# A change to a kernel

A Trainium2 kernel in raw Bass. Each change is traced through the code before it is run; then its result is given, and at the end why.

## The inputs

The reference program's inputs, by name, type and shape:

~~~text
L0_attn_hidden_states: float32 [32, 256, 128]
L0_attn_rel_pos: float32 [1]
L0_attn_Wq: float32 [128, 128]
L0_attn_Wk: float32 [128, 128]
L0_attn_Wv: float32 [128, 128]
L0_attn_Wo: float32 [128, 128]
L0_ffn_w_router: float32 [16, 128]
L0_ffn_gate_up_proj: float32 [16, 128, 512]
L0_ffn_down_proj: float32 [16, 256, 128]
L0_ffn_w_gate: float32 [256, 128]
L0_ffn_w_up: float32 [256, 128]
L0_ffn_w_down: float32 [128, 256]
L1_attn_Wq: float32 [128, 128]
L1_attn_bq: float32 [128]
L1_attn_Wk: float32 [128, 128]
L1_attn_bk: float32 [128]
L1_attn_Wv: float32 [128, 128]
L1_attn_bv: float32 [128]
L1_attn_Wo: float32 [128, 128]
L1_attn_bo: float32 [128]
L1_ffn_attention_mask: float32 [4, 1, 512, 512]
L1_ffn_position_ids: int32 [4, 512]
L1_ffn_router_w: float32 [128, 1]
L1_ffn_router_b: float32 [1]
L1_ffn_wq: float32 [128, 128]
L1_ffn_wk: float32 [128, 128]
L1_ffn_wv: float32 [128, 128]
L1_ffn_wo: float32 [128, 128]
L1_ffn_w1: float32 [128, 512]
L1_ffn_w2: float32 [512, 128]
L1_ffn_ln1: float32 [128]
L1_ffn_ln2: float32 [128]
~~~

## The kernel

This version passes the check below. Parts that the changes do not touch are left out, as marked.

~~~python
from contextlib import ExitStack
import numpy as np
import concourse.bass as bass
from concourse import mybir
F32 = mybir.dt.float32
BF16 = mybir.dt.bfloat16
I32 = mybir.dt.int32
U32 = mybir.dt.uint32
ALU = mybir.AluOpType
ACT = mybir.ActivationFunctionType
AX = mybir.AxisListType
P = 128
B, S, D = 32, 256, 128
TPS = S // P
NT = B * TPS
# ... lines 16 to 26 left out
EARLY = B - 4
# ... lines 28 to 35 left out
def pipeline(engine, steps, n, first, turns=2):
# ... lines 37 to 48 left out
    for it in range(n, n + 1 + max(lag for _, lag in steps)):
# ... lines 50 to 72 left out
def retention_phase(nc, w, keep):
    with Memory(nc) as m:
        x_sb, h2_all, h2T_all, logits_all = keep["x"], keep["h2"], keep["h2T"], keep["logits"]
        ident = keep["ident"]
# ... lines 77 to 164 left out
        FIRST_LOADS = ((ident, "ident"), (wq, "r_wq"), (wk, "r_wk"), (wv, "r_wv"), (q_scale, "q_scale"), (k_decay, "k_decay"))
# ... lines 166 to 170 left out
        def _(sp):
# ... lines 172 to 192 left out
        def _(pool):
# ... lines 194 to 234 left out
        def _(dve):
# ... lines 236 to 313 left out
        def _(act):
# ... lines 315 to 365 left out
        def _(pe):
            pe.wait_ge(loaded, LOADED)
            def transpose_h(s, p, r):
# ... lines 369 to 371 left out
                for t in range(TPS):
                    ins = nc.tensor.transpose(ps_turns[:, 0, t * P:(t + 1) * P], h[:, p, t], ident[:])
# ... lines 374 to 426 left out
            def transpose_h2(s, p, r):
# ... lines 428 to 430 left out
                for t in range(TPS):
                    ins = nc.tensor.transpose(ps_tail[:, t * P:(t + 1) * P], h2[:, p, t], ident[:])
# ... lines 433 to 441 left out
def constants():
# ... lines 443 to 452 left out
    return {"decay": f(decay), "q_decay": f(q_decay), "k_decay": f(k_decay), "own_head": f(own), "q_scale": f(q_scale),
            "ident": f(np.eye(P))}
# ... lines 455 to 471 left out
def mixture_phase(nc, w, keep, block, holder):
    with Memory(nc, holder) as m:
        x_sb, h2_all, h2T_all, logits = keep["x"], keep["h2"], keep["h2T"], keep["logits"]
        ident, w_up = keep["ident"], keep["expert_up"]
        sorted_in, y_rows, ids = keep["sorted_in"], keep["y_rows"], keep["ids"]
        tables_of = keep["tables"]
        before, rank, tile_no = tables_of["before"], tables_of["rank"], tables_of["tile_no"]
# ... lines 479 to 508 left out
        bank = [banks[:, i] for i in range(8)]
# ... lines 510 to 543 left out
        def _(sp):
            sp.dma_start(w_down[:], w["ed"]).then_inc(down_loaded, 16)
            for name, to in keep["late"].items():
# ... lines 547 to 560 left out
            sp.wait_ge(late_loaded, 16 * len(keep["late"]))
        @block.gpsimd
        def _(pool):
# ... lines 564 to 587 left out
        def _(dve):
# ... lines 589 to 593 left out
            late = slice(EARLY * TPS, NT)
            LATE_TILES = NT - EARLY * TPS
            over_experts = lambda a: a[:, late].unsqueeze(2).to_broadcast([P, LATE_TILES, NE])
            over_tiles = lambda a: a[:].unsqueeze(1).to_broadcast([P, LATE_TILES, NE])
            nc.vector.tensor_reduce(best[:, late], logits[:, late], AX.X, ALU.max).then_inc(best_done, 1)
            dve.wait_ge(best_done, 1)
            chained(nc.vector.tensor_tensor(work[:, late], logits[:, late], over_experts(best), ALU.is_equal))
            chained(nc.vector.tensor_tensor(work[:, late], work[:, late], over_tiles(rank), ALU.mult))
            chained(nc.vector.tensor_reduce(first[:, late], work[:, late], AX.X, ALU.max))
            nc.vector.tensor_tensor(chosen[:, late], over_tiles(rank), over_experts(first),
# ... lines 604 to 683 left out
        def _(act):
# ... lines 685 to 715 left out
        def _(pe):
# ... lines 717 to 756 left out
            def read_experts(first):
                pairs = range(first, min(first + RING, NX // PAIR))
                _, values = nc.values_load_multi_w_load_instructions(
# ... lines 760 to 769 left out
            def transpose_xe(t, p, r):
                after(pe, xe_loaded[p], 16 * (r + 1))
                after(pe, xeT_copied, t - 1)
                for j in range(PAIR):
                    ins = nc.tensor.transpose(bank[6 + p % 2][:, j * P:(j + 1) * P], xe[:, p, j, 0:D], ident[:])
# ... lines 775 to 782 left out
            def transpose_hidden(t, p, r):
# ... lines 784 to 787 left out
                for j in range(PAIR):
                    for f in range(EB):
                        ins = nc.tensor.transpose(bank[4][:, (j * EB + f) * P:(j * EB + f + 1) * P],
                                                  hidden_e[:, p % 2, j, f * P:(f + 1) * P], ident[:])
# ... lines 792 to 819 left out
UNIT = 4
# ... lines 821 to 828 left out
SLOT_OF = {(kind, j): slot for kind, j, _, slot in UNITS}
# ... lines 830 to 833 left out
def attention_phase(nc, w, keep, out, block, holder):
    with Memory(nc, holder) as m:
        x_sb, given = keep["x"], keep["h2"]
        ident = keep["ident"]
        y_loaded = keep["y_loaded"]
        late = keep["late"]
        wq, wk, wv, wo = late["a_wq"], late["a_wk"], late["a_wv"], late["a_wo"]
        bq, bk, bv, bo, router = late["a_bq"], late["a_bk"], late["a_bv"], late["a_bo"], late["d_rw"]
# ... lines 842 to 859 left out
        part_dram = nc.dram_tensor("part_dram", (2, HALVES, SLOTS, AD, HH, S), BF16, kind="Internal").ap()
# ... lines 861 to 882 left out
        slots = [m.psum(f"a_slot{i}", [P, UNIT, S]) for i in range(3)]
# ... lines 884 to 908 left out
        m_filled = m.sem("a_m_filled")
        m_read = m.sem("a_m_read")
# ... lines 911 to 941 left out
        def _(sp):
# ... lines 943 to 955 left out
            def store_parts(s, p, r):
                slots = lambda half, first, end: part_dram[p, half, first:end].rearrange("a d h s -> (d h) a s")
                rows = lambda half: part[half * HH * AD:(half + 1) * HH * AD, p].rearrange("r w a s -> r (w a) s")
                after(sp, part_step, 8 * s + 4)
                for half in range(HALVES):
                    after(sp, filled[p][half], twice(8 * FILLS, r))
                    sp.dma_start(slots(half, 2 * PARTS, SLOTS), rows(half)[:, PARTS:2 * PARTS - 1]
                                 ).then_inc(part_stored[p][half], 16)
                after(sp, part_step, 8 * (s + 1))
                for half in range(HALVES):
                    sp.dma_start(slots(half, 0, 2 * PARTS), rows(half)).then_inc(part_stored[p][half], 16)
# ... lines 967 to 996 left out
        def _(pool):
# ... lines 998 to 1089 left out
        def _(dve):
# ... lines 1091 to 1093 left out
            nc.vector.tensor_copy(ident_b[:], ident[:])
# ... lines 1095 to 1123 left out
            def maximum(j):
                half, t, g = j // 4, j % 4 // 2, j % 2
                def step(s, p, r):
# ... lines 1127 to 1129 left out
                    nc.vector.tensor_reduce(neg_max[:, p, half, t, g * UNIT:(g + 1) * UNIT], slots[SLOT_OF["m", j]][:],
# ... lines 1131 to 1147 left out
                                        ).then_inc(y_added, 1)
            def y_is_added(s, p, r):
                after(dve, y_added, s + 1)
            def stats3_of(s, p, r):
                for t in range(TPS):
                    nc.vector.bn_stats(stats3[:, p, t], x_sb[:, s * TPS + t, :]).then_inc(stats3_part, 1)
            def settle3(s, p, r):
                after(dve, stats3_part, TPS * (s + 1))
            def moments3(s, p, r):
                for t in range(TPS):
                    ins = nc.vector.bn_aggr(mv3[:, p, t], stats3[:, p, t])
                ins.then_inc(stats3_done, 1)
            def add_up(s, p, r):
                after(dve, product_done, s + 1)
                nc.vector.tensor_reduce(w_tok[:, bass.ds(s * TPS, TPS)], product[:, p], AX.X, ALU.add).then_inc(w_done, 1)
            pipeline(dve, [(given_added, 0), (maximum(0), 4), (add_up, 9), (add_y, 7), (maximum(1), 4),
                           (maximum(2), 4), (moments3, 8), (stats_of, 0), (y_is_added, 7), (maximum(3), 4),
                           (normalise, 6), (maximum(4), 4), (moments, 1), (stats3_of, 7), (maximum(5), 4),
                           (settle3, 7), (maximum(6), 4), (settle, 0), (moments_early, 0), (maximum(7), 4),
                           (preset_v_pad, 2)], B, B)
        @block.scalar
        def _(act):
            act.wait_ge(y_loaded[0], 16)
            act.wait_ge(weights_ready, 1)
            nc.scalar.preload_act_table(ACT.Exp)
            def copy_hT(s, p, r):
                after(act, hT_done, s + 1)
                after(act, v_done, s - 1)
                nc.scalar.copy(hT[:, p], ps_misc[:, 0:S]).then_inc(hT_copied, 1)
            def copy_v(s, p, r):
                after(act, v_done, s + 1)
                after(act, v_padded, s - 1)
                nc.scalar.copy(v_tok[:, p], ps_misc[:, 0:S].rearrange("p (t d) -> p t d", t=TPS)).then_inc(v_copied, 1)
            def norm(s, p, r):
                after(act, shift_done, s + 1)
                after(act, hT_done, s - 1)
                for t in range(TPS):
                    ins = nc.scalar.activation(h[:, p, t], x_sb[:, s * TPS + t, :], ACT.Identity,
                                               bias=shift[:, p, t:t + 1], scale=rstd[:, p, t:t + 1])
                ins.then_inc(h_done, 1)
            def copy_qk(s, p, r):
                after(act, qk_done, s + 1)
                after(act, part_step, 8 * (s - 1))
                nc.scalar.activation(qk[:, p, 0], ps_misc[:, 0:S], ACT.Identity, bias=bq_scaled[:], scale=SCALE)
                nc.scalar.activation(qk[:, p, 1], ps_misc[:, S:], ACT.Identity, bias=bk[:]).then_inc(qk_copied, 1)
            def copy_maxT(half):
                def step(s, p, r):
                    after(act, maxT_done, HALVES * s + half + 1)
                    after(act, max_in[1 - p][half], 16 * (r + p))
                    nc.scalar.copy(max_T[:, half], ps_misc[:].bitcast(BF16)[0:PARTS * HH, 0:S]).then_inc(maxT_copied, 1)
                return step
            def exponential(j):
                def step(s, p, r):
                    after(act, e_filled, M_UNITS * s + j + 1)
                    after(act, o_done, AG * s + j // 2 - 1)
                    nc.scalar.activation(pT[:, j % PT_RING], slots[SLOT_OF["e", j]][:], ACT.Exp).then_inc(e_read, 1)
                return step
            def copy_o(half):
                def step(s, p, r):
                    after(act, o_done, AG * s + 2 * half + 2)
                    after(act, otok_done, s)
                    nc.scalar.copy(oT_pad[:, half], ps_o[:, half]).then_inc(o_copied, 1)
                return step
            def copy_oT(s, p, r):
                after(act, oT_done, s + 1)
                after(act, y_done, s - 1)
                nc.scalar.copy(oT[:, p], ps_misc[:, 0:S]).then_inc(oT_copied, 1)
            def norm3(s, p, r):
                after(act, shift3_done, s + 1)
                for t in range(TPS):
                    ins = nc.scalar.activation(given[:, s * TPS + t, 0:D], x_sb[:, s * TPS + t, :], ACT.Identity,
                                               bias=shift3[:, p, t:t + 1], scale=rstd3[:, p, t:t + 1])
                ins.then_inc(h3_done, 1)
            pipeline(act, [(copy_qk, 1), (exponential(4), 4), (copy_maxT(0), 3), (copy_o(0), 4),
                           (exponential(5), 4), (exponential(6), 4), (copy_v, 1), (exponential(7), 4),
                           (copy_oT, 5), (exponential(0), 3), (norm, 0), (copy_maxT(1), 3), (exponential(1), 3),
                           (copy_o(1), 4), (copy_hT, 0), (exponential(2), 3), (exponential(3), 3),
                           (norm3, 6)], B, B)
        @block.tensor
        def _(pe):
# ... lines 1228 to 1233 stand in the diff
                found = set()
                for back in range(1, 2 * M_UNITS + 1):
                    other, i, other_lag, other_slot = UNITS[(at - back) % (2 * M_UNITS)]
                    if other_slot != slot or other in found or found and not isinstance(s, int):
                        continue
                    found.add(other)
                    s_other = s + lag - other_lag - (1 if back > at else 0)
                    after_most(pe, m_read if other == "m" else e_read, M_UNITS * s_other + i + 1, ALL_M)
# ... lines 1242 to 1247 stand in the diff
                    for q in range(UNIT):
                        head = g * UNIT + q
                        ins = nc.tensor.matmul(slots[SLOT_OF["m", j]][:, q],
                                               q_stack[0:QK_ROWS, p, half, head, t * P:(t + 1) * P],
                                               k_stack[0:QK_ROWS, p, half, head], start=True, stop=True)
                    ins.then_inc(m_filled, 1)
                return step
            def for_exponential(j):
                half, g, t = j // 4, j % 4 // 2, j % 2
                def step(s, p, r):
                    if j == 0 and isinstance(s, int) and s == 0:
                        pe.wait_ge(ones_in, 16 * 2 * HALVES)
                    if j % 4 == 0:
                        after(pe, max_in[p][half], 16 * (r + 1))
                    free_slot("e", j, s)
                    for q in range(UNIT):
                        head = g * UNIT + q
                        ins = nc.tensor.matmul(slots[SLOT_OF["e", j]][:, q],
                                               k_stack[0:EXP_ROWS, p, half, head, t * P:(t + 1) * P],
                                               q_stack[0:EXP_ROWS, p, half, head], start=True, stop=True)
                    ins.then_inc(e_filled, 1)
                return step
            def values(g):
                def step(s, p, r):
                    if g == 0:
                        after(pe, v_padded, s + 1)
                    if g % 2 == 0:
                        after(pe, o_copied, HALVES * s + g // 2)
                    after(pe, e_read, M_UNITS * s + 2 * g + 2)
                    for t in range(TPS):
                        for q in range(UNIT):
                            ins = nc.tensor.matmul(ps_o[q * APAD:(q + 1) * APAD, g // 2], v_pad[:, p, t, g * UNIT + q],
                                                   pT[:, (2 * g + t) % PT_RING, q], start=g % 2 == 0 and t == 0,
                                                   stop=g % 2 == 1 and t == TPS - 1, skip_group_check=True)
                    ins.then_inc(o_done, 1)
                return step
            TURNS = (("v", 2, v_copied, 1, 0), ("oT", 6, oT_copied, 1, 0), ("y", 6, y_added, 1, 0),
                     ("max1", 4, maxT_copied, 2, 1), ("hT", 1, hT_copied, 1, 0), ("token", 5, otok_copied, 1, 0),
                     ("qk", 1, qk_copied, 1, 0), ("max0", 3, maxT_copied, 2, 0))
            def misc_free(name, s):
                at = [turn[0] for turn in TURNS].index(name)
                lag = TURNS[at][1]
                for n, (_, other_lag, read, per, which) in enumerate(TURNS):
                    if isinstance(s, int) or n == (at - 1) % len(TURNS):
                        other = s + lag - other_lag - (1 if n >= at else 0)
                        if isinstance(s, int):
                            if other < 0:
                                continue
                            other = min(other, B - 1)
                        after(pe, read, per * other + which + 1)
            def transpose_h(s, p, r):
                after(pe, h_done, s + 1)
                misc_free("hT", s)
                for t in range(TPS):
                    ins = nc.tensor.transpose(ps_misc[:, t * P:(t + 1) * P], h[:, p, t], ident[:])
                ins.then_inc(hT_done, 1)
            def transpose_max(half):
                def step(s, p, r):
                    after(pe, max_step, 8 * s + 4 * half + 4)
                    misc_free(f"max{half}", s)
                    for t in range(TPS):
                        ins = nc.tensor.transpose(ps_misc[:].bitcast(BF16)[0:PARTS * HH, t * P:(t + 1) * P],
                                                  max_part[:, half, t].rearrange("p a h -> p (a h)"), ident_b[:])
                    ins.then_inc(maxT_done, 1)
                return step
            def by_token(s, p, r):
                after(pe, o_copied, HALVES * (s + 1))
                misc_free("token", s)
                for t in range(TPS):
                    for half in range(HALVES):
                        n = t * HALVES + half
# ... lines 1319 to 1324 stand in the diff
                nc.tensor.matmul(ps_misc[:, S:], wk[:], hT[:, p], start=True, stop=True).then_inc(qk_done, 1)
            def project_v(s, p, r):
                after(pe, hT_copied, s + 1)
                misc_free("v", s)
                for t in range(TPS):
                    ins = nc.tensor.matmul(ps_misc[:, t * D:(t + 1) * D], hT[:, p, t * P:(t + 1) * P], wv[:],
                                           start=True, stop=True)
                ins.then_inc(v_done, 1)
            def transpose_o(s, p, r):
                after(pe, otok_copied, s + 1)
                misc_free("oT", s)
                for t in range(TPS):
                    ins = nc.tensor.transpose(ps_misc[:, t * P:(t + 1) * P],
                                              o_tok[:, p, t], ident[:])
                ins.then_inc(oT_done, 1)
            def output(s, p, r):
                after(pe, oT_copied, s + 1)
                misc_free("y", s)
                for t in range(TPS):
                    ins = nc.tensor.matmul(ps_misc[:, t * D:(t + 1) * D], oT[:, p, t * P:(t + 1) * P], wo[:],
                                           start=True, stop=True)
                ins.then_inc(y_done, 1)
            pipeline(pe, [(for_exponential(6), 5), (project_v, 2), (for_maximum(7), 4), (for_exponential(7), 5),
                          (values(2), 5), (for_maximum(0), 3), (transpose_o, 6), (for_exponential(0), 4),
                          (for_maximum(1), 3), (output, 6), (for_exponential(1), 4), (for_maximum(2), 3),
                          (transpose_max(1), 4), (values(3), 5), (transpose_h, 1), (for_exponential(2), 4),
                          (for_maximum(3), 3), (for_exponential(3), 4), (by_token, 5), (values(0), 4),
                          (for_maximum(4), 3), (project_qk, 1), (for_maximum(5), 3), (for_exponential(4), 4),
                          (for_maximum(6), 3), (transpose_max(0), 3), (values(1), 4),
                          (for_exponential(5), 4)], B, B)
def by_half(weight):
    return np.ascontiguousarray(weight.reshape(-1, HALVES, HH, AD).transpose(0, 1, 3, 2).reshape(-1, D))
def by_pair(rows):
    return np.ascontiguousarray(rows.reshape(HALVES, 2, UNIT, AD, -1).transpose(0, 2, 1, 3, 4).reshape(D, -1))
SEL = S // 8
GB = P // SEL
G = B // GB
HG = 4
QUADS = D // SEL
HQ = SEL // AD
UNITS_D = 2 * QUADS
FF = 512
FB = FF // P
LATE = {"a_wq": [P, D], "a_wk": [P, D], "a_wv": [P, D], "a_wo": [P, D], "a_bq": [P, 1], "a_bk": [P, 1], "a_bv": [P, D],
        "a_bo": [P, D], "d_rw": [P, D], "d_rb": [P, 1], "d_wqkv": [P, 3 * D], "d_wo": [P, D],
        "d_ln1": [P, 1], "d_ln2": [P, 1], "d_own_k": [P, HQ], "d_own_v": [P, HQ], "d_pick": [B, GB, G],
        "d_row": [P, G], "d_row_ids": [P, G], "d_real": [P, 1], "d_inv": [P, AD // 2], "d_column": [P, TPS]}
IDS = 4
RMS_EPS = 1e-6
TWO_PI = 2 * np.pi
C1 = 6.28125
C2 = float(np.float32(np.round((TWO_PI - C1) * 2.0 ** 21) / 2.0 ** 21))
C3 = float(TWO_PI - C1 - C2)
ROUND = 1.5 * 2.0 ** 23
LOWEST = -3.0e38
UNREAL = -3.3e38
def routed_phase(nc, w, keep, out):
    with Memory(nc) as m:
        x_sb, table, w_tok = keep["x"], keep["h2"], keep["w_tok"]
        ident = keep["ident"]
        WT = D + 1
        t = keep["late"]
        w1 = m.sbuf("d_w1", [P, FF])
        w2 = m.sbuf("d_w2", [P, FB, D])
        pos_i = m.sbuf("d_pos_i", [P, NT], I32)
        half_pow = m.sbuf("d_half_pow", [P, HG])
        ones_b = m.sbuf("d_ones_b", [B, P], BF16)
        w_row = m.sbuf("d_w_row", [B, S])
        top = m.sbuf("d_top", [B, SEL])
        top_u = m.sbuf("d_top_u", [B, SEL], U32)
        top_i = m.sbuf("d_top_i", [B, SEL])
        coef_row = m.sbuf("d_coef_row", [B, SEL])
        spread_i = m.sbuf("d_spread_i", [B, B, SEL], BF16)
        row_f = m.sbuf("d_row_f", [P, G])
        rows = m.sbuf("d_rows", [P, G], I32)
        row_ids_f = m.sbuf("d_row_ids_f", [P, G])
        rows_ids = m.sbuf("d_rows_ids", [P, G], I32)
        w_sel = m.sbuf("d_w_sel", [P, G])
        coef = m.sbuf("d_coef", [P, G])
        one_hot = m.sbuf("d_one_hot", [P, TPS, B * SEL])
# ... lines 1405 to 1503 left out
        def _(sp):
# ... lines 1505 to 1509 left out
        def _(pool):
# ... lines 1511 to 1538 left out
        def _(dve):
# ... lines 1540 to 1555 left out
            for half in range(2):
                v.tensor_tensor(spread_i[:, some_b[half]], top_i[:].unsqueeze(1).to_broadcast([B, B // 2, SEL]),
                                ident[0:B, some_b[half]].unsqueeze(2).to_broadcast([B, B // 2, SEL]), ALU.mult
# ... lines 1559 to 1707 left out
        def _(act):
# ... lines 1709 to 1828 left out
        def _(pe):
            for c in range(TPS):
                ins = nc.tensor.transpose(ps[0:B, 0, c * P:(c + 1) * P], w_tok[:].rearrange("p (b c) -> p b c", c=TPS)[:, :, c],
                                          ident[:])
# ... lines 1833 to 1846 left out
            def transpose_xn(n, value):
                bank = T2_BANK[n % 2] if n >= 2 else 2 + n
                pe.wait_ge(xn_done, n + 1)
                for i in range(HG):
                    ins = nc.tensor.transpose(ps[:, bank, i * P:(i + 1) * P], value[:, n % 2 * HG + i], ident[:])
                ins.then_inc(xnT_done, 1)
            def project_qk(half):
                pe.wait_ge(xnT_copied, half + 1)
                pe.wait_ge(h_copied, half + 1)
                for i in range(HG):
                    ins = nc.tensor.matmul(ps[:, 4 + 2 * half + i // 2, i % 2 * 2 * D:(i % 2 + 1) * 2 * D],
                                           xnT[:, half * HG + i], t["d_wqkv"][:, 0:2 * D], start=True, stop=True)
                ins.then_inc(qk_done, 1)
            def transpose_mask(n):
                pe.wait_ge(clamped, n // 2 + 1)
                for i in range(2):
                    for c in range(TPS):
                        ins = nc.tensor.transpose(ps[:, (0, 1, 6, 7)[n], (i * TPS + c) * P:(i * TPS + c + 1) * P],
                                                  mask_rows[:, 2 * n + i, c * P:(c + 1) * P], ident[:])
# ... lines 1866 to 1877 left out
            def transpose_qk(half):
                pe.wait_ge(roped, half + 1)
                after(pe, k_ready, half)
                for which in range(2):
                    for i in range(HG):
                        ins = nc.tensor.transpose(ps[:, 2 + which, i * P:(i + 1) * P],
                                                  qk[:, i, which * AH:(which + 1) * AH].rearrange("p h e -> p (h e)"), ident[:])
# ... lines 1885 to 1899 left out
            def project_v(g):
# ... lines 1901 to 1906 left out
                for b in range(GB):
                    for h in range(HQ):
                        ins = nc.tensor.matmul(ps[h * SEL:(h + 1) * SEL, V_BANK[g], b * D:(b + 1) * D],
                                               xnT[:, g, b * SEL:(b + 1) * SEL], t["d_wqkv"][:, 2 * D:3 * D],
                                               start=True, stop=True)
                ins.then_inc(v_done, 1)
            def transpose_prob(u):
                pe.wait_ge(exp_done, u + 1)
                for i in range(HG):
                    ins = nc.tensor.transpose(ps[:, BANK[u], i * P:(i + 1) * P],
                                              prob[:, u, i].rearrange("p h j -> p (h j)"), ident[:])
# ... lines 1918 to 1932 left out
            def transpose_o(half):
                pe.wait_ge(normed, QUADS * (half + 1))
                for i in range(HG):
                    ins = nc.tensor.transpose(ps[:, OT_BANK[half], i * P:(i + 1) * P],
                                              o_tok[:, half * HG + i].rearrange("p a n -> p (a n)"), ident[:])
# ... lines 1938 to 2057 left out
def two_layers(nc, w, out):
    with Memory(nc) as m:
        internal = lambda name, rows, width: nc.dram_tensor(name, (rows, width), F32, kind="Internal").ap()
        keep = {"x": m.sbuf("x", [P, NT, D]), "h2": m.sbuf("h2", [P, NT, W]), "ident": m.sbuf("ident", [P, P]),
# ... lines 2062 to 2064 left out
        keep["late"] = {name: m.sbuf(name, shape) for name, shape in LATE.items()}
        early = Memory(nc).__enter__()
        keep.update(h2T=early.sbuf("h2T", [P, B * S]), ids=early.sbuf("ids", [P, NX + NT]), logits=early.sbuf("logits", [P, NT, NE]),
                    expert_up=early.sbuf("expert_up", [P, NE, 2 * EF]), best=early.sbuf("best", [P, NT]),
                    first=early.sbuf("first", [P, NT]), work=early.sbuf("work", [P, NT, NE]),
                    chosen=early.sbuf("chosen", [P, NT, NE], BF16),
                    tables={"rank": early.sbuf("rank", [P, NE]), "before": early.sbuf("before", [P, P]),
                            "tile_no": early.sbuf("tile_no", [1, NX]),
# ... lines 2073 to 2082 left out
def layouts(inputs):
# ... lines 2084 to 2088 left out
    w = {**constants(), **constants2(), **constants4(),
# ... lines 2090 to 2099 left out
         "d_wqkv": np.concatenate([f1["wq"], f1["wk"], f1["wv"]], 1), "d_wo": f1["wo"],
# ... lines 2101 to 2117 left out
~~~

## The check

Each version is built for the chip and then run in the instruction-level simulator with its race detector on. The run must end, and the outputs must be finite and agree with the reference within bounds. A version can fail by a data race, a semaphore race, a deadlock, NaN or inf, wrong values, a read of memory that it has not written, or a refusal by the build. The simulator fills memory that was never written with NaN and refuses most reads of bytes that still belong to an earlier tile.

## Change 1, to the kernel above

~~~diff
--- before.py
+++ after.py
@@ -1228,6 +1228,11 @@
             pe.wait_ge(y_loaded[0], 16)
             nc.tensor.matmul(ps_misc[:, 0:D], bv[:], wo[:], start=True, stop=True).then_inc(bias_sum, 1)
             pe.wait_ge(weights_ready, 1)
+            EARLY_PRODUCTS, FIRST_SCORES = 5, 7
+            def keep_warm(times):
+                for _ in range(times):
+                    nc.tensor.matmul(slots[2][:, 0], ident[:], late["d_wqkv"][:, 0:S], start=True, stop=True)
+            keep_warm(EARLY_PRODUCTS)
             def free_slot(kind, j, s):
                 at = [unit[:2] for unit in UNITS].index((kind, j))
                 lag, slot = UNITS[at][2:]
@@ -1242,6 +1247,8 @@
             def for_maximum(j):
                 half, t, g = j // 4, j % 4 // 2, j % 2
                 def step(s, p, r):
+                    if j == 0 and s == 0:
+                        keep_warm(FIRST_SCORES)
                     if j % 4 == 0:
                         after(pe, filled[p][half], 16 * FILLS * (r + 1))
                     free_slot("m", j, s)
@@ -1319,6 +1326,8 @@
                         ins = nc.tensor.transpose(ps_misc[:, n * P:(n + 1) * P], oT_pad[:, half, t * P:(t + 1) * P], ident[:])
                 ins.then_inc(otok_done, 1)
             def project_qk(s, p, r):
+                if s < 3:
+                    keep_warm(1)
                 after(pe, hT_copied, s + 1)
                 misc_free("qk", s)
                 nc.tensor.matmul(ps_misc[:, 0:S], wq[:], hT[:, p], start=True, stop=True)
~~~

### Trace

1. Hunks in order.
 - Hunk 1, PE preamble: defines `keep_warm(times)`, a matmul of `ident[:]` by `late["d_wqkv"][:, 0:S]` into `slots[2][:, 0]`, with no wait and no increment; five run after `pe.wait_ge(weights_ready, 1)`.
 - Hunk 2, `for_maximum`: seven more when `j == 0 and s == 0`, ahead of that step's waits.
 - Hunk 3, `project_qk`: one more when `s < 3`, ahead of its two waits.

2. Operands. `ident` is [128, 128] and `d_wqkv` is [P, 3*D] = [128, 384]; columns 0:256 are inside. The output is 128 partitions by 256 fp32, 1 KiB of a 2 KiB bank, and the target is PSUM, as a matmul needs. Both inputs are in SBUF and fp32.

3. Is `d_wqkv` loaded by then? SP starts every tensor of `keep["late"]` and executes `sp.wait_ge(late_loaded, 16 * len(keep["late"]))`. PE already reads `bv` and `wo`, members of the same dict, after `y_loaded[0]`. The line that issues the `y_loaded` transfer is left out; if it follows on SP, the wait covers `d_wqkv` equally. No printed line shows it unloaded.

4. Does `start=True` harm an accumulation group? The Trainium skill says a first matmul clears the written bits of its whole bank in the quadrants written. `slots` holds 3 × 4 × 256 fp32, two banks per slot, and every score matmul has `start=True, stop=True`. The only accumulating group is in `ps_o`, another tensor. The bits are harmless.

5. Is `s` an integer in `s < 3`? `isinstance(s, int)` shows that steps can take loop values, but this call passes `B, B` for `n` and `first`. Lines 37 to 48 are left out; nothing printed proves a refusal.

6. The first five products: PE has not yet written a score, so no reader of this phase's slot exists. The earlier phase's banks are separated by lines not printed, with `y_loaded[0]` and `weights_ready` awaited in front.

7. The seven at `for_maximum(0)`, s = 0: its lag is 3, so trip 3. The exponentials have lags 4 and 5 and `for_maximum(7)` has lag 4, so none ran. No score is in any slot, and products on PE complete in order. These seven are closed by the lags.

8. `project_qk` has lag 1, so its extra products fall in trips 1, 2 and 3 (s = 0, 1, 2). In trips 1 and 2 no score exists. Trip 3 differs. PE's list order gives `for_maximum(0)`, (1), (2), (3), (4), all for s = 0, and then `project_qk` for s = 2. Five score units have been written when the extra product issues.

9. Does slot 2 hold one of those five? The `UNITS` table is left out, so this must be inferred. `free_slot` walks back over 16 units and, for one slot, looks for the latest unit of each kind in `found`; that search makes sense if slots are shared between maxima and exponentials. A round robin over three slots in PE's order e6, m7, e7, m0, e0, m1, e1, m2, e2, m3, e3, m4 puts m0 to m4 at positions 3, 5, 7, 9, 11, remainders 0, 2, 1, 0, 2. Here m1 and m4 are in slot 2. A shift by one puts m2 there, a shift by two m0 and m3.

10. Is the last such score read before the overwrite? DVE reads it with `tensor_reduce(..., slots[SLOT_OF["m", j]][:], ...)` and raises `m_read`. With no shift, m4 sits unread in slot 2 directly before `project_qk`. With a shift, m4's own `free_slot` wait covers only its slot's previous maximum, m1, so m2 or m3 is still uncovered. `after(pe, hT_copied, s + 1)` and `misc_free("qk", s)` come after the product, and neither concerns `m_read`.

11. Thus the extra PE write and DVE's read of the same bank and quadrants have no order. The Trainium skill says a TensorE write with a VectorE read in one bank and quadrant at once raises a collision. If the write came first, the head's scores would also be replaced. The finding would vanish only if slot 2 were kept for exponentials, whose first write is in trip 4.

12. No semaphore count changes, so deadlock and semaphore races have no source. The forecast is a data race on slot 2 in trip 3, ranked ahead of the wrong values that the same write could give; the unprinted slot table is the remaining doubt.

Verdict before the run: it fails with a data race (chance of passing: 27 in 100).

### Result

The version failed with a data race.

~~~text
PsumBankConflict: PSUM bank conflict (core 0): PE WRITE(a_slot2) and the earlier DVE READ(a_slot2) both use PSUM bank 4, partitions 0-31, and nothing orders them: the earlier instruction is DVE instruction #760 and engine PE is only synchronized with DVE instructions through #756.
Prior Instruction I-11837 : DVE TensorReduce wait:S[a_m_filled]>=4 out=[dt.float32@a_neg_max_set+12:[[64, 128], [1, 4]]] in=[dt.float32@a_slot2_set:[[1024, 128], [256, 4], [1, 256]]] op=AluOpType.max axis=AxisListType.X negate=True  update:S[a_m_read]++1
Current Instruction I-14991 :  PE Matmult out=[dt.float32@a_slot2_set:[[1024, 128], [1, 256]]] in=[dt.float32@d_wqkv_set:[[384, 128], [1, 256]], dt.float32@ident_set:[[128, 128], [1, 128]]] start_tensor_calc=True stop_tensor_calc=True tile_size=(128, 128) tile_position=(0, 0) 
~~~

## Trying a fix

Steps 8 to 11 found it. `a_neg_max+12` and `a_m_filled>=4` identify m3, DVE #760, which fits step 9's shift by two. PE knows DVE only through #756. The product at `s == 2` needs `m_read` at 4 first; its place ahead of `hT_copied` can stay.

~~~diff
--- before.py
+++ after.py
@@ -1327,4 +1327,6 @@
                 ins.then_inc(otok_done, 1)
             def project_qk(s, p, r):
+                if s == 2:
+                    pe.wait_ge(m_read, 4)
                 if s < 3:
                     keep_warm(1)
~~~

A count of 4 puts the reads of m0 and m3 before the product; m4 in slot 2 would already have waited for m3. The new risk is a deadlock, but the first four maxima need only fills issued earlier on PE, and `transpose_max(0)` later in that trip likely waits for the same maxima. A later `m_read` increment follows the counted ones on DVE. Left-out DVE steps are the remaining doubt. Chance of passing: 90 in 100.

The patched version passed the check.

The run bears out the wait: with the fourth `m_read` counted before the product, the check ends clean; it was not run on a chip. The patch cures the fault and keeps every product. It gives up the overlap of `project_qk` for s = 2 with those reads. With `UNITS` left out, the try inferred from `free_slot` and the message that `m4` lies outside slot 2, and it could not rule out a deadlock through left-out DVE steps; the clean run settles both for the simulator.

## Why change 1 failed

A write into a shared slot must be ordered after the last read of what the slot holds; queue order on PE orders nothing on DVE. Before the change, a score's own writer took that wait through `free_slot`. The Trainium skill says a TensorE write meeting a VectorE read in one bank and quadrant raises a collision on the chip. If the write lands first, that unit's first head (`q = 0`) loses its scores (not run).

The trace in hindsight. The finding is the real cause. Steps 8 to 10 decided it, and they hold: s = 2 plus lag 1 is trip 3, and the remainders 0, 2, 1, 0, 2 recount.

Step 9 rested on the left-out `UNITS` table and left three placements open; the message fits its shift by two. The left-out load order in step 3, the integer `s` in step 5 and the early products in steps 6 and 7 are settled for the simulator, since the patched version keeps them. Step 11 goes too far in saying that the finding would vanish only if slot 2 were kept for exponentials: a slot 2 that held `m5` or later maxima, and none of `m0` to `m4`, would have had no score written before the product either.

To carry over. When dummy matmuls are added into a live PSUM slot of a lagged pipeline, convert each step index to its trip and check which units written earlier in that trip, or before it, are still unread. A guard on the step index must stop before the first real write to that slot, or the product must be ordered after the last read of what the slot holds, through a wait that PE has already taken or one of its own.
